# Reordering of the attention chunk pipeline on all four compute engines (step order in the GpSimd, Scalar, Tensor and Vector programs)

A Trainium2 kernel in raw Bass, reviewed for correctness before it was run.

## The reference

~~~python
import numpy as np
import jax
import jax.numpy as jnp
def _softmax(x, axis=-1):
    return jax.nn.softmax(x, axis=axis)
def _gelu(x):
    return jax.nn.gelu(x, approximate=True)
def _silu(x):
    return jax.nn.silu(x)
def _sigmoid(x):
    return jax.nn.sigmoid(x)
def _layernorm(x, axis=-1, eps=1e-05):
    m = jnp.mean(x, axis=axis, keepdims=True)
    v = jnp.var(x, axis=axis, keepdims=True)
    return (x - m) / jnp.sqrt(v + eps)
def _scatter_add(tgt, idx, src, axis=0):
    return tgt.at[idx].add(src)
def _segment_sum(src, seg, n):
    return jax.ops.segment_sum(src, seg, n)
kernel_name = 'mk_prb_d1_jaxref_r4_e9536c'
def setup_inputs(seed: int=0):
    np.random.seed(seed)
    _w = jnp.asarray
    def _L0_attn_setup():
        import jax, jax.numpy as jnp
        import numpy as np
        D_MODEL = 256
        N_HEADS = 16
        D_HEAD = D_MODEL // N_HEADS
        B, T = (2, 512)
        EPS = 1e-05
        key = jax.random.key(seed)
        ks = jax.random.split(key, 5)
        s = 1.0 / np.sqrt(D_MODEL)
        return {'x': jax.random.normal(ks[0], (B, T, D_MODEL), dtype=jnp.float32), 'W_q': jax.random.normal(ks[1], (D_MODEL, D_MODEL), dtype=jnp.float32) * s, 'W_k': jax.random.normal(ks[2], (D_MODEL, D_MODEL), dtype=jnp.float32) * s, 'W_v': jax.random.normal(ks[3], (D_MODEL, D_MODEL), dtype=jnp.float32) * s, 'W_o': jax.random.normal(ks[4], (D_MODEL, D_MODEL), dtype=jnp.float32) * s, 'gn_weight': jnp.ones((D_MODEL,), dtype=jnp.float32), 'gn_bias': jnp.zeros((D_MODEL,), dtype=jnp.float32)}
    _L0_attn_in = _L0_attn_setup()
    def _L0_ffn_setup():
        import jax, jax.numpy as jnp
        import numpy as np
        D, H, O, E, TOPK = (256, 1024, 256, 8, 2)
        B, L = (2, 512)
        ROUTE_SCALE = 1.0
        key = jax.random.key(seed)
        ks = jax.random.split(key, 7)
        gb = float(np.sqrt(6.0 / (E + D)))
        return {'x': jax.random.normal(ks[0], (B, L, D), dtype=jnp.float32), 'gate_w': jax.random.uniform(ks[1], (E, D), jnp.float32, -gb, gb), 'gate_b': jnp.zeros((E,), jnp.float32), 'w1': jax.random.normal(ks[2], (E, D, H), jnp.float32) * 0.02, 'b1': jnp.zeros((E, H), jnp.float32), 'w2': jax.random.normal(ks[3], (E, H, O), jnp.float32) * 0.02, 'b2': jnp.zeros((E, O), jnp.float32)}
    _L0_ffn_in = _L0_ffn_setup()
    _d = {'L0_attn_x': _L0_attn_in['x'], 'L0_attn_W_q': _L0_attn_in['W_q'], 'L0_attn_W_k': _L0_attn_in['W_k'], 'L0_attn_W_v': _L0_attn_in['W_v'], 'L0_attn_W_o': _L0_attn_in['W_o'], 'L0_attn_gn_weight': _L0_attn_in['gn_weight'], 'L0_attn_gn_bias': _L0_attn_in['gn_bias'], 'L0_ffn_gate_w': _L0_ffn_in['gate_w'], 'L0_ffn_gate_b': _L0_ffn_in['gate_b'], 'L0_ffn_w1': _L0_ffn_in['w1'], 'L0_ffn_b1': _L0_ffn_in['b1'], 'L0_ffn_w2': _L0_ffn_in['w2'], 'L0_ffn_b2': _L0_ffn_in['b2']}
    _x0 = _d['L0_attn_x']
    _d['L0_attn_x'] = jax.random.normal(jax.random.fold_in(jax.random.key(seed), 1), (4, 1024, 256), dtype=_x0.dtype)
    del _x0
    return _d
def reference(L0_attn_x, L0_attn_W_q, L0_attn_W_k, L0_attn_W_v, L0_attn_W_o, L0_attn_gn_weight, L0_attn_gn_bias, L0_ffn_gate_w, L0_ffn_gate_b, L0_ffn_w1, L0_ffn_b1, L0_ffn_w2, L0_ffn_b2):
    def _L0_attn_ref(x, W_q, W_k, W_v, W_o, gn_weight, gn_bias):
        import jax, jax.numpy as jnp
        import numpy as np
        D_MODEL = 256
        N_HEADS = 16
        D_HEAD = D_MODEL // N_HEADS
        B, T = (2, 512)
        EPS = 1e-05
        b, t, dm = x.shape
        h, dh = (N_HEADS, D_HEAD)
        gammas = 1.0 - 2.0 ** (-5.0 - jnp.arange(h, dtype=jnp.float32))
        q = (x @ W_q.T).reshape(b, t, h, dh)
        k = (x @ W_k.T).reshape(b, t, h, dh)
        v = (x @ W_v.T).reshape(b, t, h, dh)
        idx = jnp.arange(t)
        diff = idx[:, None] - idx[None, :]
        pow_ = jnp.maximum(diff, 0).astype(jnp.float32)
        decay = jnp.where(diff >= 0, gammas[:, None, None] ** pow_, 0.0)
        scale = jnp.sqrt(jnp.float32(dh))
        attn = jnp.einsum('bihd,bjhd->bhij', q, k) * decay[None] / scale
        y = jnp.einsum('bhij,bjhd->bihd', attn, v)
        mean = y.mean(axis=(1, 3), keepdims=True)
        var = y.var(axis=(1, 3), keepdims=True)
        yn = (y - mean) / jnp.sqrt(var + EPS)
        yn = yn.reshape(b, t, dm) * gn_weight + gn_bias
        return yn @ W_o.T
    def _L0_ffn_ref(x, gate_w, gate_b, w1, b1, w2, b2):
        import jax, jax.numpy as jnp
        import numpy as np
        D, H, O, E, TOPK = (256, 1024, 256, 8, 2)
        B, L = (2, 512)
        ROUTE_SCALE = 1.0
        Bb, Ll, Dd = x.shape
        N = Bb * Ll
        x_flat = x.reshape(N, Dd)
        logits = x_flat @ gate_w.T + gate_b
        probs = jax.nn.softmax(logits * ROUTE_SCALE, axis=-1)
        topk_vals, topk_idx = jax.lax.top_k(probs, TOPK)
        dense_gate = jnp.zeros((N, E), probs.dtype).at[jnp.arange(N)[:, None], topk_idx].set(topk_vals)
        h = jax.nn.relu(jnp.einsum('nd,edh->neh', x_flat, w1) + b1)
        y = jnp.einsum('neh,eho->neo', h, w2) + b2
        out_flat = jnp.einsum('ne,neo->no', dense_gate, y)
        return out_flat.reshape(Bb, Ll, O)
    x = L0_attn_x
    xn = _layernorm(x, axis=-1)
    x = x + _L0_attn_ref(xn, L0_attn_W_q, L0_attn_W_k, L0_attn_W_v, L0_attn_W_o, L0_attn_gn_weight, L0_attn_gn_bias) + _L0_ffn_ref(xn, L0_ffn_gate_w, L0_ffn_gate_b, L0_ffn_w1, L0_ffn_b1, L0_ffn_w2, L0_ffn_b2)
    return x
_drawn_inputs = setup_inputs
def setup_inputs(seed=0):
    import zlib
    import numpy as np
    out = dict(_drawn_inputs(seed))
    spreads = {'L0_attn_gn_weight': (1.0, 0.2),
     'L0_attn_gn_bias': (0.0, 0.1),
     'L0_ffn_gate_b': (0.0, 0.721),
     'L0_ffn_b1': (0.0, 0.474),
     'L0_ffn_b2': (0.0, 0.1)}
    factors = {}
    for name, (base, spread) in spreads.items():
        noise = np.random.default_rng([zlib.crc32(name.encode()), seed]).standard_normal(out[name].shape)
        drawn = base * np.exp(spread * noise) if base else spread * noise
        out[name] = jnp.asarray(drawn.astype(out[name].dtype))
    for name, factor in factors.items():
        out[name] = (out[name] * factor).astype(out[name].dtype)
    return out
~~~

## The kernel before

This version passed the check below.

Parts that the change does not touch are left out, as marked.

~~~python
from contextlib import ExitStack
import numpy as np
import concourse.bass as bass
from concourse import mybir
F32 = mybir.dt.float32
FR = mybir.dt.float32r
BF16 = mybir.dt.bfloat16
I32 = mybir.dt.int32
ALU = mybir.AluOpType
ACT = mybir.ActivationFunctionType
AX = mybir.AxisListType.X
P = 128
B, T, D = 4, 1024, 256
KC = D // P
NT = B * T // P
CB = T // P
H, DH = 16, 16
HP = P // DH
HB = 4
NB = H // HB
QH = 2
QR = QH * DH
E, F = 8, 1024
FC = F // P
SLOT = 256
SJ = SLOT // P
NS = (2 * NT * P - E) // SLOT + E
NK = NT * P // SLOT
EPS = 1e-5
GRP = 4
NG = NT // GRP
BIG = 1e30
W = D + 2
PASSES = ((0, 0), (0, 1), (1, 0))
def constants():
# ... lines 36 to 44 left out
    cols = {
# ... lines 46 to 52 left out
        "slot_rows": np.tile(np.arange(NK) * float(SLOT), (P, 1)),
        "slot_no": np.tile(np.arange(NS) * 1.0, (P, 1)),
        "pair_no": (np.arange(NT)[None, :, None] * P + i[:, None, None]).repeat(2, 2).reshape(P, -1) * 2.0
        + np.tile([0.0, 1.0], NT),
        "spare_no": 2.0 * NT * P + i[:, None] * SJ + np.arange(SJ)[None, :],
        "own_head": (local[:, None] % QH == np.arange(QH)[None, :]) * 1.0,
        "rank_low": np.tile(E - np.arange(E) * 1.0, (P, 1)),
# ... lines 60 to 80 left out
def build(nc, where, x, wq_t, wkv_t, wo_t, gn, gate_t, gate_b, w1, w2, b1, b2, const, out):
    xs_rows = nc.dram_tensor("xs_rows", [NS * SLOT, W], F32).ap()
    pair_rows = nc.dram_tensor("pair_rows", [2 * NT * P + SLOT, D], F32).ap()
# ... lines 84 to 87 left out
    with ExitStack() as ctx:
        def sb(name, shape, dt=F32):
            return ctx.enter_context(nc.sbuf_tensor(name, shape, dt))
        def sem(name):
            return ctx.enter_context(nc.semaphore(name))
# ... lines 93 to 106 left out
        C = {k: cst[:, a:b] for k, (a, b) in where.items()}
# ... lines 108 to 161 left out
        state_r = fr(2, KC * P)
        def v_part(par, part, g0=0, groups=NB):
            return bass.AP(v_wide.tensor, v_wide[:, par, g0, part * DH:part * DH + 1].offset,
                           [list(v_wide.ap[0]), [HB * P, groups], [P + 2 * DH, HB], [1, DH]])
# ... lines 166 to 200 left out
        ps = ctx.enter_context(nc.psum_tensor("ps", [P, 8, 512], F32))
        s = {}
        for name in (
# ... lines 204 to 206 left out
            "route dve_route route_exp route_mask route_psum rows_done route_done tables_done "
            "xc0 xc1 rc0 rc1 xt_psum xt_h xt_l kv_psum q_psum k_f k_h k_l v_f v_h v_l q_f kqt_psum kqt_h kqt_l q_diag "
            "s_psum s_f s_h s_l_pool s_l_dve y_psum across_done u_psum st_t st_f st_h st_l y_f yt_psum y_t y_stats "
            "fence scat0 scat1 r_zero "
            "gn_chain gn_avg_psum gn_var gn_std gn_ab yn_f yn_h yn_l o_psum x_res_in0 x_res_in1 x_res_in2 x_res_in3 "
# ... lines 212 to 218 left out
        def _(sp):
# ... lines 220 to 232 left out
            def tokens_stage(n, par):
                sp.dma_start(x_chunk[par][:], xn[:, bass.ds(n, 1), :].rearrange("p a d -> p (a d)")).then_inc(s[f"xc{par}"], 16)
            def pairs_stage(n, par):
                sp.dma_start(pair_chunk[par][:, :, 0:D], xn[:, bass.ds(n, 1), :].to_broadcast([P, 2, D])).then_inc(s[f"rc{par}"], 16)
                sp.dma_start(pair_chunk[par][:, :, D:W], pair_info[:, bass.ds(n, 1)].rearrange("p a k w -> p (a k) w")).then_inc(s[f"rc{par}"], 16)
                sp.dma_start(row_chunk[par][:], rows2[:, bass.ds(n, 1), :].rearrange("p a d -> p (a d)")).then_inc(s[f"rc{par}"], 16)
            sp.wait_ge(s["ln_xn"], 1)
            tokens_stage(0, 0)
            tokens_stage(1, 1)
            sp.wait_ge(s["spare"], 1)
            with sp.Fori(0, NS) as sl:
                sp.dma_start(xs_slots[bass.ds(sl, 1)].rearrange("a p d -> (a p) d"),
                             spare_rows[:].rearrange("p j d -> p (j d)")).then_inc(s["spare_rows_out"], 16)
            sp.wait_ge(s["rows_done"], 2)
# ... lines 247 to 262 left out
            def expert(sl):
                return bass.ds(sp.value_load(expert_of[0:1, bass.ds(sl, 1)], min_val=0, max_val=E - 1), 1)
            def slot_load(sl, par):
                e = expert(sl)
# ... lines 267 to 274 left out
                sp.dma_start(xs[:, par].rearrange("p j d -> p (j d)"),
                             xs_slots[bass.ds(sl, 1)].rearrange("a p d -> (a p) d")).then_inc(s[f"xs_in{par}"], 16)
            def bias_load(sl, par):
                e = expert(sl)
# ... lines 279 to 282 left out
            bias_load(0, 0)
            sp.wait_ge(s["s_l_pool"], NB // 2 * NT)
            sp.wait_ge(s["s_l_dve"], NB // 2 * NT)
            slot_load(1, 1)
            def slot_step(sl, par):
# ... lines 288 to 315 left out
        def _(pool):
            nc.gpsimd.memset(spare_rows[:], 0.0).then_inc(s["zeroed"], 1)
            nc.gpsimd.memset(state_r.bitcast(F32), 0.0).then_inc(s["r_zero"], 1)
            nc.gpsimd.memset(v_wide.bitcast(F32), 0.0).then_inc(s["r_zero"], 1)
            pool.wait_ge(s["consts_in"], 16)
            pool.wait_ge(s["zeroed"], 1)
            nc.gpsimd.tensor_copy(spare_rows[:, :, D:D + 1], C["spare_no"].unsqueeze(2)).then_inc(s["spare"], 1)
            for n, dst in enumerate((wq, wkv, wo)):
                pool.wait_ge(s["w_split_h"], n + 1)
                flat = dst[:].rearrange("p s k n -> p s (k n)")
                nc.gpsimd.tensor_tensor(flat[:, 1], w_raw[n], flat[:, 0].bitcast(F32), ALU.subtract).then_inc(s["w_split_l"], 1)
            pool.wait_ge(s["spare_rows_out"], 16 * NS)
            def chunk_scatter(n, par):
                wait(pool, s["fence"], n)
                pool.wait_ge(s[f"rc{par}"], (n - par) * 24 + 48)
                nc.gpsimd.tensor_tensor(fence_out[:, 0:1], eps_col[:], eps_col[:], ALU.add).then_inc(s["fence"], 1)
                for k in range(2):
                    nc.gpsimd.indirect_dma_start(
                        xs_rows, bass.IndirectOffsetOnAxis(ap=row_chunk[par][:, k:k + 1], axis=0),
                        pair_chunk[par][:, k, :], None).then_inc(s[f"scat{par}"], 16)
            def score_low(i, par, g):
                pool.wait_ge(s["s_h"], NB * i + g + 1)
                wait(pool, s["y_psum"], i - 1)
                nc.gpsimd.tensor_tensor(s_r[:, par, 1, g], s_f[:, g],
                                        s_r[:, par, 0, g].bitcast(F32), ALU.subtract).then_inc(s["s_l_pool"], 1)
            def step(i, par):
                n, np_ = i + 1, 1 - par
                if within(i, NT):
                    score_low(i, par, 0)
                if within(i, NT):
                    score_low(i, par, 2)
                if within(n, NT):
                    pool.wait_ge(s["k_h"], n + 1)
                    nc.gpsimd.tensor_tensor(k_r[:, np_, 1], kq_f[:, np_, 0:D], k_r[:, np_, 0].bitcast(F32), ALU.subtract).then_inc(s["k_l"], 1)
                if within(i - 1, NT):
                    pool.wait_ge(s["st_h"], i)
                    nc.gpsimd.tensor_tensor(state_r[:, 1], state_f.rearrange("p c i -> p (c i)"),
                                            state_r[:, 0].bitcast(F32), ALU.subtract).then_inc(s["st_l"], 1)
                if within(i + 2, NT):
                    chunk_scatter(i + 2, par)
            run_steps(pool, -2, NT, 4, 28, step)
            def w1_low(sl, par):
                pool.wait_ge(s["w1_h"], sl + 1)
                nc.gpsimd.tensor_tensor(w1_r[par][:, 1], w1_raw[par], w1_r[par][:, 0].bitcast(F32), ALU.subtract).then_inc(s["w1_l"], 1)
            def rows_scatter(sl, par):
                pool.wait_ge(s["ys_sb"], sl + 1)
                wait(pool, s["fence"], NT + sl)
                nc.gpsimd.tensor_tensor(fence_out[:, 0:1], eps_col[:], eps_col[:], ALU.add).then_inc(s["fence"], 1)
                for j in range(SJ):
                    nc.gpsimd.indirect_dma_start(
                        pair_rows, bass.IndirectOffsetOnAxis(ap=pair_slot[:, par, j:j + 1], axis=0),
                        ys[:, j * D:(j + 1) * D], None).then_inc(s["pairs_out"], 16)
            def slot_step(sl, par):
                if within(sl + 1, NS):
                    w1_low(sl + 1, 1 - par)
                if within(sl - 1, NS):
                    rows_scatter(sl - 1, 1 - par)
            w1_low(0, 0)
            step(NT, NT % 2)
            run_steps(pool, 0, NS + 1, 2, NS - 1, slot_step)
# ... lines 376 to 379 left out
        def _(act):
# ... lines 381 to 383 left out
            def ln_copies(g, par):
                wait(act, s["ln_logit_psum"], g - 1)
                for k in range(KC):
                    act.wait_ge(s["ln_t_psum"], KC * g + k + 1)
                    nc.scalar.activation(x_grp_t[:, par, k], ps[:, 2 * par + k, :], ACT.Copy).then_inc(s["ln_t_sb"], 1)
                act.wait_ge(s["ln_xg"], g + 1)
                nc.scalar.activation(xn[:, bass.ds(g * GRP, GRP), :], x_grp[:, par], ACT.Copy).then_inc(s["ln_xn"], 1)
            def ln_logit_copy(g, par):
                act.wait_ge(s["ln_logit_psum"], g + 1)
                wait(act, s["ln_back_psum"], g - 1)
                nc.scalar.activation(logit_t[:, par], ps[0:E, 4 + par, :], ACT.Copy).then_inc(s["ln_logit_t"], 1)
            def step(g, par):
                if within(g + 1, NG):
# ... lines 397 to 401 left out
            def proj_weight_high(n):
                dst, name = ((wq, "wq_in"), (wkv, "wkv_in"), (wo, "wo_in"))[n]
                act.wait_ge(s[name], 16)
                nc.scalar.activation(dst[:].rearrange("p s k n -> p s (k n)")[:, 0], w_raw[n], ACT.Copy).then_inc(s["w_split_h"], 1)
            for g in range(-1, NG + 1):
                step(g, g % 2)
                if g >= NG - 3 and g < NG:
                    proj_weight_high(g - (NG - 3))
            def w_high(k, sl, par):
                raw, parts_ = ((w1_raw, w1_r), (w2_raw, w2_r))[k]
                act.wait_ge(s[f"w{k + 1}_in{par}"], (sl - par) * 8 + 16)
                wait(act, s["ys_psum"] if k else s["h_psum"], sl - 1 if k else FC // 2 * (sl - 1))
                nc.scalar.activation(parts_[par][:, 0], raw[par], ACT.Copy).then_inc(s[f"w{k + 1}_h"], 1)
            def score_high(i, par, g):
                act.wait_ge(s["s_f"], NB * i + g + 1)
                wait(act, s["y_psum"], i - 1)
                nc.scalar.activation(s_r[:, par, 0, g], s_f[:, g], ACT.Copy).then_inc(s["s_h"], 1)
            def chunk(i, par):
                n, np_ = i + 1, 1 - par
                if within(n, NT):
                    act.wait_ge(s["kqt_psum"], n + 1)
                    wait(act, s["across_done"], n - 1)
                    nc.scalar.activation(kq_t[:, np_, :, 0], ps[:, 5, :].rearrange("p (w n) -> p w n", w=2), ACT.Copy).then_inc(s["kqt_h"], 1)
                if within(i, NT):
                    score_high(i, par, 0)
                if within(i, NT):
                    score_high(i, par, 1)
                if within(i + 2, NT):
                    m = i + 2
                    act.wait_ge(s["xt_psum"], m + 1)
                    wait(act, s["q_psum"], m - 1)
                    nc.scalar.activation(xt[:, par, 0], ps[:, 4, 0:256], ACT.Copy).then_inc(s["xt_h"], 1)
                if isinstance(i, int) and i == -2:
                    act.wait_ge(s["r_zero"], 2)
                    act.wait_ge(s["route"], 1)
                    nc.scalar.activation(rt[2], rt[1], ACT.Exp).then_inc(s["route_exp"], 1)
                if within(n, NT):
                    act.wait_ge(s["kqt_l"], n + 1)
                    wait(act, s["s_psum"], NB * (n - 1))
                    for o in range(QH):
                        nc.scalar.activation(q_diag[:, np_, :, :, o * P:(o + 1) * P], kq_t[:, np_, 1].rearrange("p s (c i) -> p s c i", c=KC),
                                             ACT.Copy, scale=C["own_head"][:, o:o + 1]).then_inc(s["q_diag"], 1)
                if within(i, NT):
                    score_high(i, par, 2)
                if within(i, NT):
                    score_high(i, par, 3)
                if isinstance(i, int) and i == NT - 1:
                    w_high(0, 0, 0)
                if within(n, NT):
                    act.wait_ge(s["k_f"], n + 1)
                    wait(act, s["u_psum"], n - 1)
                    nc.scalar.activation(k_r[:, np_, 0], kq_f[:, np_, 0:D], ACT.Copy).then_inc(s["k_h"], 1)
                if within(i - 1, NT):
                    act.wait_ge(s["st_f"], i + 1)
                    act.wait_ge(s["across_done"], i)
                    nc.scalar.activation(state_r[:, 0], state_f.rearrange("p c i -> p (c i)"), ACT.Copy).then_inc(s["st_h"], 1)
                if within(n, NT):
                    act.wait_ge(s["v_f"], n + 1)
                    wait(act, s["y_psum"], n - 1)
                    nc.scalar.activation(v_part(np_, 0), v_f[:, np_].rearrange("p (g h d) -> p g h d", g=NB, h=HB), ACT.Copy).then_inc(s["v_h"], 1)
                if within(i - 2, NT):
                    m = i - 2
                    act.wait_ge(s["yt_psum"], m + 1)
                    nc.scalar.activation(y_t[:, bass.ds(m, 1)].rearrange("p a c i -> p (a c i)"), ps[:, 6, 0:256], ACT.Copy).then_inc(s["y_t"], 1)
                if within(i + 2, NT):
                    m = i + 2
                    act.wait_ge(s["k_f"], m + 1)
                    wait(act, s["v_l"], m - 1)
                    nc.scalar.activation(v_f[:, par], ps[:, 4, D:2 * D], ACT.Copy).then_inc(s["v_f"], 1)
            run_steps(act, -2, NT, 4, 28, chunk)
            def xs_high(sl, par):
                act.wait_ge(s["xst_psum"], sl + 1)
                wait(act, s["h_psum"], FC // 2 * sl)
                nc.scalar.activation(xs_r[:, 0], ps[:, par, :], ACT.Copy).then_inc(s["xst_h"], 1)
            def hidden(sl, par, hp):
                m = sl * (FC // 2) + hp
                act.wait_ge(s["h_psum"], m + 1)
                wait(act, s["h_l"], m - 3)
                for o in range(2):
                    last = nc.scalar.activation(h_f[hp][:, o * SLOT:(o + 1) * SLOT], ps[:, 2 + hp, o * SLOT:(o + 1) * SLOT], ACT.Relu,
                                                bias=b1_slot[:, par, 2 * hp + o:2 * hp + o + 1])
                last.then_inc(s["h_f"], 1)
            def hidden_high(sl, hp):
                act.wait_ge(s["h_f"], sl * (FC // 2) + hp + 1)
                wait(act, s["ys_psum"], sl)
                nc.scalar.activation(h_r[:, 0, hp * 2 * SLOT:(hp + 1) * 2 * SLOT], h_f[hp], ACT.Copy).then_inc(s["h_h"], 1)
            def slot_step(sl, par):
                if within(sl + 1, NS):
                    w_high(0, sl + 1, 1 - par)
                act.wait_ge(s[f"bias_in{par}"], (sl - par) * 16 + 32)
                hidden(sl, par, 0)
# ... lines 493 to 496 left out
                if within(sl + 1, NS):
                    xs_high(sl + 1, 1 - par)
                    w_high(1, sl + 1, 1 - par)
            act.wait_ge(s["across_done"], NT)
            w_high(1, 0, 0)
            xs_high(0, 0)
            chunk(NT, NT % 2)
# ... lines 504 to 514 left out
            def norm_half(hb, par):
                for c in range(KC):
                    nc.scalar.activation(y_t[:, hb * 4:hb * 4 + 4, c], y_t[:, hb * 4:hb * 4 + 4, c], ACT.Identity,
                                         scale=scale[:, hb:hb + 1, c], bias=shift[:, hb:hb + 1, c]).then_inc(s["yn_f"], 1)
                act.wait_ge(s["yn_f"], hb * 2 + 2)
                wait(act, s["o_psum"], hb - 1)
                nc.scalar.activation(yn_r[:, par, 0].rearrange("p c (t i) -> p t c i", t=4), y_t[:, hb * 4:hb * 4 + 4],
                                     ACT.Copy).then_inc(s["yn_h"], 1)
            for hb in range(2 * B):
                norm_half(hb, hb % 2)
        @block.tensor
        def _(pe):
            pe.wait_ge(s["consts_in"], 16)
            pe.wait_ge(s["small_in"], 32)
            def parts(out_ap, lhs, rhs, start, stop, **kw):
                for n, (a, b) in enumerate(PASSES):
                    last = pe.matmul(out_ap, lhs(a), rhs(b), start=start and n == 0, stop=stop and n == 2, **kw)
                return last
            def ln_transposes(g, par):
# ... lines 534 to 560 left out
            def x_transposes(n, par):
                pe.wait_ge(s[f"xc{par}"], (n - par) * 8 + 16)
                wait(pe, s["v_f"], n)
                for k in range(KC):
                    last = pe.transpose(ps[:, 4, k * P:(k + 1) * P], x_chunk[par][:, k * P:(k + 1) * P], ident)
                last.then_inc(s["xt_psum"], 1)
            def key_value_projection(n, par):
                pe.wait_ge(s["xt_h"], n + 1)
                pe.wait_ge(s["xt_l"], n + 1)
                for m, (a, b) in enumerate(PASSES):
                    for k in range(KC):
                        last = pe.matmul(ps[:, 4, :], xt[:, par, a, k * P:(k + 1) * P], wkv[:, b, k, :],
                                         start=(m == 0 and k == 0), stop=(m == 2 and k == KC - 1))
                last.then_inc(s["kv_psum"], 1)
            def query_projection(n, par):
                wait(pe, s["kqt_h"], n)
                wait(pe, s["kqt_l"], n)
                for m, (a, b) in enumerate(PASSES):
                    for k in range(KC):
                        last = pe.matmul(ps[:, 5, 0:D], xt[:, par, a, k * P:(k + 1) * P], wq[:, b, k, :],
                                         start=(m == 0 and k == 0), stop=(m == 2 and k == KC - 1))
                last.then_inc(s["q_psum"], 1)
            def kq_transposes(n, par):
                pe.wait_ge(s["k_f"], n + 1)
                pe.wait_ge(s["q_f"], n + 1)
                for c in range(2 * KC):
                    last = pe.transpose(ps[:, 5, c * P:(c + 1) * P], kq_f[:, par, c * P:(c + 1) * P], ident)
                last.then_inc(s["kqt_psum"], 1)
            def scores(n, par):
# ... lines 590 to 592 left out
                for c in range(KC):
                    for m, (a, b) in enumerate(PASSES):
                        for g in range(NB):
                            rows = slice(g * QR, (g + 1) * QR)
                            if c == 0 and m == 0:
                                wait(pe, s["s_f"], NB * (n - 1) + g + 1 if not isinstance(n, int) or n > 0 else 0)
                            last = pe.matmul(ps[:, g, c * QH * P:(c + 1) * QH * P], kq_t[rows, par, 0, a, c * P:(c + 1) * P],
                                             q_diag[rows, par, b, c], start=(m == 0), stop=(m == 2))
                            if c == KC - 1 and m == 2:
                                last.then_inc(s["s_psum"], 1)
            def across(n, par):
                wait(pe, s["st_h"], n)
                wait(pe, s["st_l"], n)
                wait(pe, s["y_f"], n)
                y_bank = ps[:, 7, :].rearrange("p (h s d) -> p h s d", h=H, s=2)
                for c in range(KC):
                    heads = y_bank[:, c * HP:(c + 1) * HP]
                    both = state_r[:, :, c * P:(c + 1) * P].rearrange("p s (h d) -> p h s d", h=HP)
                    pe.matmul(heads, kq_t[:, par, 1, 0, c * P:(c + 1) * P], both, start=(c == 0), stop=False, skip_group_check=True)
                    last = pe.matmul(heads[:, :, 0], kq_t[:, par, 1, 1, c * P:(c + 1) * P], state_r[:, 0, c * P:(c + 1) * P],
                                     start=False, stop=False, skip_group_check=True)
                last.then_inc(s["across_done"], 1)
            def inside(n, par):
                pe.wait_ge(s["s_h"], NB * (n + 1))
                pe.wait_ge(s["s_l_pool"], 2 * (n + 1))
                pe.wait_ge(s["s_l_dve"], 2 * (n + 1))
                for h in range(H):
                    g, col = h % HP // QH, (h // HP * QH + h % QH) * P
                    for a in range(2):
                        last = pe.matmul(ps[:, 7, h // HB * P:(h // HB + 1) * P],
                                         s_r[:, par, a, g, col:col + P],
                                         v_wide[:, par, h // HB, h % HB * P:(h % HB + 1) * P], start=False,
                                         stop=(h == H - 1 and a == 1), skip_group_check=True)
                last.then_inc(s["y_psum"], 1)
            def state_sums(n, par):
                pe.wait_ge(s["k_h"], n + 1)
                pe.wait_ge(s["k_l"], n + 1)
                pe.wait_ge(s["v_h"], n + 1)
                pe.wait_ge(s["v_l"], n + 1)
                wait(pe, s["y_t"], n - 1)
                for c in range(KC):
                    last = parts(ps[:, 6, 256 + c * P:256 + (c + 1) * P], lambda a: k_r[:, par, a, c * P:(c + 1) * P],
                                 lambda b: v_part(par, b, c * HP // HB, HP // HB), c == 0, c == KC - 1, skip_group_check=True)
                last.then_inc(s["u_psum"], 1)
            def y_transposes(n, par):
                pe.wait_ge(s["y_f"], n + 1)
                wait(pe, s["y_t"], n)
                pe.wait_ge(s["st_t"], min(n + 2, NT) if isinstance(n, int) else n + 2)
                for c in range(KC):
                    last = pe.transpose(ps[:, 6, c * P:(c + 1) * P], y_f[:, par, c * P:(c + 1) * P], ident)
                last.then_inc(s["yt_psum"], 1)
            def chunk(i, par):
                if within(i + 1, NT):
                    kq_transposes(i + 1, 1 - par)
                if within(i, NT):
                    scores(i, par)
                if within(i + 2, NT):
                    x_transposes(i + 2, par)
                if within(i - 1, NT):
                    state_sums(i - 1, 1 - par)
                if within(i - 1, NT):
                    inside(i - 1, 1 - par)
                if within(i - 2, NT):
                    y_transposes(i - 2, par)
                if within(i + 2, NT):
                    key_value_projection(i + 2, par)
                if within(i + 2, NT):
                    query_projection(i + 2, par)
                if within(i, NT):
                    across(i, par)
            pe.wait_ge(s["ln_logit"], NG)
            x_transposes(0, 0)
            pe.wait_ge(s["w_split_h"], 3)
            pe.wait_ge(s["w_split_l"], 3)
            key_value_projection(0, 0)
            query_projection(0, 0)
            pe.wait_ge(s["route_mask"], 1)
            pe.wait_ge(s["tables_done"], 3)
            for k in range(2):
                last = pe.matmul(ps[:, 6 + k, 0:NT * E], token_sets[:, k], mask_bf[:], start=True, stop=True)
            last.then_inc(s["route_psum"], 1)
            chunk(-1, 1)
            pe.wait_ge(s["rows_done"], 2)
            pe.wait_ge(s["r_zero"], 2)
            run_steps(pe, 0, NT, 4, 28, chunk)
# ... lines 678 to 685 left out
            def layer1(sl, par):
# ... lines 687 to 690 left out
                for hp in range(FC // 2):
                    wait(pe, s["h_f"], (sl - 1) * (FC // 2) + hp + 1 if not isinstance(sl, int) or sl else 0)
                    for o in range(2):
                        for m, (a, b) in enumerate(PASSES):
                            for k in range(KC):
                                at = k * F + (2 * hp + o) * P
                                last = pe.matmul(ps[:, 2 + hp, o * SLOT:(o + 1) * SLOT], w1_r[par][:, a, at:at + P],
                                                 xs_r[:, b, k * SLOT:(k + 1) * SLOT],
                                                 start=(m == 0 and k == 0), stop=(m == 2 and k == KC - 1))
                    last.then_inc(s["h_psum"], 1)
            def layer2(sl, par):
# ... lines 702 to 704 left out
                for hc in range(FC):
                    if hc % 2 == 0:
                        pe.wait_ge(s["h_l"], sl * (FC // 2) + hc // 2 + 1)
                    for j in range(SJ):
                        at = hc * SLOT + j * P
                        last = parts(ps[:, 6 + par, j * D:(j + 1) * D], lambda a: h_r[:, a, at:at + P],
                                     lambda b: w2_r[par][:, b, hc * D:(hc + 1) * D], hc == 0 and j == 0, hc == FC - 1, skip_group_check=True)
                last.then_inc(s["ys_psum"], 1)
            def slot_step(sl, par):
# ... lines 714 to 716 left out
                layer2(sl, par)
            pe.wait_ge(s["s_f"], NT * NB)
            slot_transposes(0, 0)
            chunk(NT, NT % 2)
# ... lines 721 to 730 left out
            def out_half(hb, par):
# ... lines 732 to 734 left out
                for t in range(4):
                    for m, (a, b) in enumerate(PASSES):
                        for k in range(KC):
                            last = pe.matmul(ps[:, par * 2 + t // 2, t % 2 * D:(t % 2 + 1) * D], yn_r[:, par, a, k, t * P:(t + 1) * P], wo[:, b, k, :],
                                             start=(m == 0 and k == 0 and t % 2 == 0), stop=(m == 2 and k == KC - 1), skip_group_check=True)
                last.then_inc(s["o_psum"], 1)
            run_steps(pe, 0, 2 * B, 2, 2 * B, out_half)
        @block.vector
        def _(dve):
# ... lines 744 to 763 left out
            def ln_logit(g, par):
                dve.wait_ge(s["small_in"], 32)
                dve.wait_ge(s["ln_back_psum"], g + 1)
                nc.vector.tensor_tensor(logits[:, bass.ds(g * GRP, GRP), :], ps[:, 6 + par, 0:GRP * E].rearrange("p (t e) -> p t e", t=GRP),
                                        gate_bias[:].unsqueeze(1).to_broadcast([P, GRP, E]), ALU.add).then_inc(s["ln_logit"], 1)
            def ln_step(g, par):
# ... lines 770 to 788 left out
            V = nc.vector
# ... lines 790 to 847 left out
            def experts_of_slots():
# ... lines 849 to 852 left out
                V.tensor_copy(expert_of[:], slot_expert[:]).then_inc(s["route_done"], 1)
            def tokens_low(m, par):
                dve.wait_ge(s["xt_h"], m + 1)
                wait(dve, s["q_psum"], m - 1)
                V.tensor_tensor(xt[:, par, 1], ps[:, 4, 0:256], xt[:, par, 0].bitcast(F32), ALU.subtract).then_inc(s["xt_l"], 1)
            def keys(m, par):
                dve.wait_ge(s["kv_psum"], m + 1)
                wait(dve, s["k_l"], m - 1)
                wait(dve, s["kqt_psum"], m - 1)
                V.tensor_tensor(kq_f[:, par, 0:D], ps[:, 4, 0:D], C["tab_k"], ALU.mult).then_inc(s["k_f"], 1)
            def queries(m, par):
                dve.wait_ge(s["q_psum"], m + 1)
                V.tensor_tensor(kq_f[:, par, D:2 * D], ps[:, 5, 0:D], C["tab_q"], ALU.mult).then_inc(s["q_f"], 1)
            def transposed_low(n, par):
                dve.wait_ge(s["kqt_h"], n + 1)
                wait(dve, s["across_done"], n - 1)
                V.tensor_tensor(kq_t[:, par, :, 1], ps[:, 5, :].rearrange("p (w n) -> p w n", w=2),
                                kq_t[:, par, :, 0].bitcast(F32), ALU.subtract).then_inc(s["kqt_l"], 1)
            def values_low(n, par):
                dve.wait_ge(s["v_h"], n + 1)
                V.tensor_tensor(v_part(par, 1), v_f[:, par].rearrange("p (g h d) -> p g h d", g=NB, h=HB),
                                v_part(par, 0).bitcast(F32), ALU.subtract).then_inc(s["v_l"], 1)
            def score_low(i, par, g):
                dve.wait_ge(s["s_h"], NB * i + g + 1)
                wait(dve, s["y_psum"], i - 1)
                V.tensor_tensor(s_r[:, par, 1, g], s_f[:, g], s_r[:, par, 0, g].bitcast(F32), ALU.subtract).then_inc(s["s_l_dve"], 1)
            def masked_scores(i, g):
                dve.wait_ge(s["s_psum"], NB * i + g + 1)
                low = s["s_l_pool"] if g % 2 == 0 else s["s_l_dve"]
                wait(dve, low, 2 * (i - 1) + g // 2 + 1 if not isinstance(i, int) or i > 0 else 0)
                V.tensor_tensor(s_f[:, g].rearrange("p (h i) -> p h i", h=HB), ps[:, g, :].rearrange("p (h i) -> p h i", h=HB),
                                C["causal"].unsqueeze(1).to_broadcast([P, HB, P]), ALU.mult).then_inc(s["s_f"], 1)
            def state_sum(m):
                dve.wait_ge(s["u_psum"], m + 1)
                dve.wait_ge(s["st_f"], m + 1)
                V.tensor_tensor(state_t, ps[:, 6, 256:512].rearrange("p (c i) -> p c i", c=KC), state_f, ALU.add).then_inc(s["st_t"], 1)
            def new_state(m):
                dve.wait_ge(s["st_t"], m + 1)
                wait(dve, s["st_h"], m)
                wait(dve, s["st_l"], m)
                V.scalar_tensor_tensor(state_f, state_t, C["keep"][:, bass.ds(m + 1, 1)], decay, ALU.mult, ALU.mult).then_inc(s["st_f"], 1)
            def output_stats(m):
                dve.wait_ge(s["y_t"], m + 1)
                for c in range(KC):
                    V.bn_stats(y_stats[:, c, bass.ds(m, 1)].rearrange("p a k -> p (a k)"),
                               y_t[:, bass.ds(m, 1), c].rearrange("p a i -> p (a i)")).then_inc(s["y_stats"], 1)
            def output_sum(m, par):
                dve.wait_ge(s["y_psum"], m + 1)
                wait(dve, s["yt_psum"], m - 1)
                V.tensor_reduce(y_f[:, par].rearrange("p (h d) -> p h d", h=H),
                                ps[:, 7, :].rearrange("p (h s d) -> p h d s", h=H, s=2), AX, ALU.add).then_inc(s["y_f"], 1)
            def chunk(i, par):
                if within(i + 1, NT):
                    transposed_low(i + 1, 1 - par)
                if within(i, NT):
                    masked_scores(i, 0)
                if within(i, NT):
                    masked_scores(i, 1)
                if within(i, NT):
                    masked_scores(i, 2)
                if within(i, NT):
                    masked_scores(i, 3)
                if within(i + 2, NT):
                    tokens_low(i + 2, par)
                if within(i, NT):
                    score_low(i, par, 1)
                if within(i - 1, NT):
                    state_sum(i - 1)
                if within(i - 1, NT):
                    new_state(i - 1)
                if within(i, NT):
                    score_low(i, par, 3)
                if within(i - 3, NT):
                    output_stats(i - 3)
                if within(i - 1, NT):
                    output_sum(i - 1, 1 - par)
                if within(i + 1, NT):
                    values_low(i + 1, 1 - par)
                if within(i + 2, NT):
                    keys(i + 2, par)
                if within(i + 2, NT):
                    queries(i + 2, par)
            shifted_logits()
            tokens_low(0, 0)
            first_expert()
            second_expert()
            keys(0, 0)
            queries(0, 0)
            slots_of_experts()
            transposed_low(0, 0)
            gate_values()
            tokens_low(1, 1)
            rows_of_tokens()
            values_low(0, 0)
            keys(1, 1)
            queries(1, 1)
            experts_of_slots()
            dve.wait_ge(s["ln_xn"], NG)
            V.memset(state_f, 0.0).then_inc(s["st_f"], 1)
            run_steps(dve, 0, NT, 4, 28, chunk)
            def xs_low(sl, par):
                dve.wait_ge(s["xst_h"], sl + 1)
                wait(dve, s["h_psum"], FC // 2 * sl)
                V.tensor_tensor(xs_r[:, 1], ps[:, par, :], xs_r[:, 0].bitcast(F32), ALU.subtract).then_inc(s["xst_l"], 1)
# ... lines 957 to 991 left out
            chunk(NT + 2, NT % 2)
            dve.wait_ge(s["u_psum"], NT)
            w2_low(0, 0)
            slot_step(0, 0)
# ... lines 996 to 1025 left out
            def low_half(hb, par):
                dve.wait_ge(s["yn_h"], hb + 1)
                wait(dve, s["o_psum"], hb - 1)
                V.tensor_tensor(yn_r[:, par, 1].rearrange("p c (t i) -> p t c i", t=4), y_t[:, hb * 4:hb * 4 + 4],
                                yn_r[:, par, 0].bitcast(F32).rearrange("p c (t i) -> p t c i", t=4), ALU.subtract).then_inc(s["yn_l"], 1)
            def out_half(hb, par):
# ... lines 1032 to 1044 left out
def kernel(L0_attn_x, L0_attn_W_q, L0_attn_W_k, L0_attn_W_v, L0_attn_W_o, L0_attn_gn_weight, L0_attn_gn_bias,
# ... lines 1046 to 1067 left out
    args = {k: nc.dram_tensor(k, v.shape, mybir.dt.from_np(v.dtype), kind="ExternalInput").ap() for k, v in arrays.items()}
    out = nc.dram_tensor("out", (B, T, D), F32, kind="ExternalOutput").ap()
# ... lines 1070 to 1073 left out
~~~

## The change

The change reorders the per-chunk work of the attention pipeline so that the recurrent state path starts each trip. State sums, the state update and the key split come first, and score splitting is spread between them. The transposes of finished outputs move ahead of the `inside` matmuls. On the Scalar and Vector engines the value work moves to the end of the trip, so that neither engine idles on the projection. Buffers, arithmetic and semaphore targets stay the same; only the issue order inside `chunk` and `step` differs.

~~~diff
--- before.py
+++ after.py
@@ -339,19 +339,19 @@
                 nc.gpsimd.tensor_tensor(s_r[:, par, 1, g], s_f[:, g],
                                         s_r[:, par, 0, g].bitcast(F32), ALU.subtract).then_inc(s["s_l_pool"], 1)
             def step(i, par):
                 n, np_ = i + 1, 1 - par
-                if within(i, NT):
-                    score_low(i, par, 0)
-                if within(i, NT):
-                    score_low(i, par, 2)
                 if within(n, NT):
                     pool.wait_ge(s["k_h"], n + 1)
                     nc.gpsimd.tensor_tensor(k_r[:, np_, 1], kq_f[:, np_, 0:D], k_r[:, np_, 0].bitcast(F32), ALU.subtract).then_inc(s["k_l"], 1)
+                if within(i, NT):
+                    score_low(i, par, 0)
                 if within(i - 1, NT):
                     pool.wait_ge(s["st_h"], i)
                     nc.gpsimd.tensor_tensor(state_r[:, 1], state_f.rearrange("p c i -> p (c i)"),
                                             state_r[:, 0].bitcast(F32), ALU.subtract).then_inc(s["st_l"], 1)
+                if within(i, NT):
+                    score_low(i, par, 2)
                 if within(i + 2, NT):
                     chunk_scatter(i + 2, par)
             run_steps(pool, -2, NT, 4, 28, step)
             def w1_low(sl, par):
@@ -421,12 +421,12 @@
                 if within(n, NT):
                     act.wait_ge(s["kqt_psum"], n + 1)
                     wait(act, s["across_done"], n - 1)
                     nc.scalar.activation(kq_t[:, np_, :, 0], ps[:, 5, :].rearrange("p (w n) -> p w n", w=2), ACT.Copy).then_inc(s["kqt_h"], 1)
-                if within(i, NT):
-                    score_high(i, par, 0)
-                if within(i, NT):
-                    score_high(i, par, 1)
+                if within(n, NT):
+                    act.wait_ge(s["k_f"], n + 1)
+                    wait(act, s["u_psum"], n - 1)
+                    nc.scalar.activation(k_r[:, np_, 0], kq_f[:, np_, 0:D], ACT.Copy).then_inc(s["k_h"], 1)
                 if within(i + 2, NT):
                     m = i + 2
                     act.wait_ge(s["xt_psum"], m + 1)
                     wait(act, s["q_psum"], m - 1)
@@ -434,41 +434,41 @@
                 if isinstance(i, int) and i == -2:
                     act.wait_ge(s["r_zero"], 2)
                     act.wait_ge(s["route"], 1)
                     nc.scalar.activation(rt[2], rt[1], ACT.Exp).then_inc(s["route_exp"], 1)
+                if within(i, NT):
+                    score_high(i, par, 0)
+                if within(i - 1, NT):
+                    act.wait_ge(s["st_f"], i + 1)
+                    act.wait_ge(s["across_done"], i)
+                    nc.scalar.activation(state_r[:, 0], state_f.rearrange("p c i -> p (c i)"), ACT.Copy).then_inc(s["st_h"], 1)
+                if within(i, NT):
+                    score_high(i, par, 1)
+                if within(i, NT):
+                    score_high(i, par, 2)
+                if within(i - 2, NT):
+                    m = i - 2
+                    act.wait_ge(s["yt_psum"], m + 1)
+                    nc.scalar.activation(y_t[:, bass.ds(m, 1)].rearrange("p a c i -> p (a c i)"), ps[:, 6, 0:256], ACT.Copy).then_inc(s["y_t"], 1)
+                if within(i, NT):
+                    score_high(i, par, 3)
+                if isinstance(i, int) and i == NT - 1:
+                    w_high(0, 0, 0)
                 if within(n, NT):
                     act.wait_ge(s["kqt_l"], n + 1)
                     wait(act, s["s_psum"], NB * (n - 1))
                     for o in range(QH):
                         nc.scalar.activation(q_diag[:, np_, :, :, o * P:(o + 1) * P], kq_t[:, np_, 1].rearrange("p s (c i) -> p s c i", c=KC),
                                              ACT.Copy, scale=C["own_head"][:, o:o + 1]).then_inc(s["q_diag"], 1)
-                if within(i, NT):
-                    score_high(i, par, 2)
-                if within(i, NT):
-                    score_high(i, par, 3)
-                if isinstance(i, int) and i == NT - 1:
-                    w_high(0, 0, 0)
-                if within(n, NT):
-                    act.wait_ge(s["k_f"], n + 1)
-                    wait(act, s["u_psum"], n - 1)
-                    nc.scalar.activation(k_r[:, np_, 0], kq_f[:, np_, 0:D], ACT.Copy).then_inc(s["k_h"], 1)
-                if within(i - 1, NT):
-                    act.wait_ge(s["st_f"], i + 1)
-                    act.wait_ge(s["across_done"], i)
-                    nc.scalar.activation(state_r[:, 0], state_f.rearrange("p c i -> p (c i)"), ACT.Copy).then_inc(s["st_h"], 1)
-                if within(n, NT):
-                    act.wait_ge(s["v_f"], n + 1)
-                    wait(act, s["y_psum"], n - 1)
-                    nc.scalar.activation(v_part(np_, 0), v_f[:, np_].rearrange("p (g h d) -> p g h d", g=NB, h=HB), ACT.Copy).then_inc(s["v_h"], 1)
-                if within(i - 2, NT):
-                    m = i - 2
-                    act.wait_ge(s["yt_psum"], m + 1)
-                    nc.scalar.activation(y_t[:, bass.ds(m, 1)].rearrange("p a c i -> p (a c i)"), ps[:, 6, 0:256], ACT.Copy).then_inc(s["y_t"], 1)
                 if within(i + 2, NT):
                     m = i + 2
                     act.wait_ge(s["k_f"], m + 1)
                     wait(act, s["v_l"], m - 1)
                     nc.scalar.activation(v_f[:, par], ps[:, 4, D:2 * D], ACT.Copy).then_inc(s["v_f"], 1)
+                if within(n, NT):
+                    act.wait_ge(s["v_f"], n + 1)
+                    wait(act, s["y_psum"], n - 1)
+                    nc.scalar.activation(v_part(np_, 0), v_f[:, np_].rearrange("p (g h d) -> p g h d", g=NB, h=HB), ACT.Copy).then_inc(s["v_h"], 1)
             run_steps(act, -2, NT, 4, 28, chunk)
             def xs_high(sl, par):
                 act.wait_ge(s["xst_psum"], sl + 1)
                 wait(act, s["h_psum"], FC // 2 * sl)
@@ -641,20 +641,20 @@
                 for c in range(KC):
                     last = pe.transpose(ps[:, 6, c * P:(c + 1) * P], y_f[:, par, c * P:(c + 1) * P], ident)
                 last.then_inc(s["yt_psum"], 1)
             def chunk(i, par):
+                if within(i - 1, NT):
+                    state_sums(i - 1, 1 - par)
                 if within(i + 1, NT):
                     kq_transposes(i + 1, 1 - par)
                 if within(i, NT):
                     scores(i, par)
                 if within(i + 2, NT):
                     x_transposes(i + 2, par)
-                if within(i - 1, NT):
-                    state_sums(i - 1, 1 - par)
+                if within(i - 2, NT):
+                    y_transposes(i - 2, par)
                 if within(i - 1, NT):
                     inside(i - 1, 1 - par)
-                if within(i - 2, NT):
-                    y_transposes(i - 2, par)
                 if within(i + 2, NT):
                     key_value_projection(i + 2, par)
                 if within(i + 2, NT):
                     query_projection(i + 2, par)
@@ -901,38 +901,38 @@
                 wait(dve, s["yt_psum"], m - 1)
                 V.tensor_reduce(y_f[:, par].rearrange("p (h d) -> p h d", h=H),
                                 ps[:, 7, :].rearrange("p (h s d) -> p h d s", h=H, s=2), AX, ALU.add).then_inc(s["y_f"], 1)
             def chunk(i, par):
-                if within(i + 1, NT):
-                    transposed_low(i + 1, 1 - par)
-                if within(i, NT):
-                    masked_scores(i, 0)
-                if within(i, NT):
-                    masked_scores(i, 1)
-                if within(i, NT):
-                    masked_scores(i, 2)
-                if within(i, NT):
-                    masked_scores(i, 3)
-                if within(i + 2, NT):
-                    tokens_low(i + 2, par)
-                if within(i, NT):
-                    score_low(i, par, 1)
                 if within(i - 1, NT):
                     state_sum(i - 1)
                 if within(i - 1, NT):
                     new_state(i - 1)
                 if within(i, NT):
-                    score_low(i, par, 3)
+                    masked_scores(i, 0)
+                if within(i + 1, NT):
+                    transposed_low(i + 1, 1 - par)
+                if within(i, NT):
+                    masked_scores(i, 1)
+                if within(i, NT):
+                    masked_scores(i, 2)
+                if within(i + 2, NT):
+                    tokens_low(i + 2, par)
+                if within(i, NT):
+                    masked_scores(i, 3)
+                if within(i - 1, NT):
+                    output_sum(i - 1, 1 - par)
                 if within(i - 3, NT):
                     output_stats(i - 3)
-                if within(i - 1, NT):
-                    output_sum(i - 1, 1 - par)
-                if within(i + 1, NT):
-                    values_low(i + 1, 1 - par)
                 if within(i + 2, NT):
                     keys(i + 2, par)
                 if within(i + 2, NT):
                     queries(i + 2, par)
+                if within(i, NT):
+                    score_low(i, par, 1)
+                if within(i + 1, NT):
+                    values_low(i + 1, 1 - par)
+                if within(i, NT):
+                    score_low(i, par, 3)
             shifted_logits()
             tokens_low(0, 0)
             first_expert()
             second_expert()
~~~

## The check

The check is the build for the chip, then a run in the instruction-level simulator with its race detector on. The run must end, and the outputs must be finite and agree with the reference within bounds. The ways it can end:

A. it passes
B. a data race: two accesses to the same memory (SBUF, PSUM or DRAM) that nothing orders, a PSUM bank conflict among them
C. a semaphore race: a wait that different increments can meet, or an increment or clear that is not ordered with a wait and can change what the wait sees
D. deadlock or hang: instructions wait on each other for ever, whether the build finds the cycle, the simulator stops, or the run times out
E. NaN or inf turns up in an output or on the way
F. wrong values: finite, but they differ from the reference by more than the check allows
G. a read of memory that was never written or still holds another tile's data, or an access out of bounds
H. the build refuses the kernel: no space, an operand or instruction that the hardware rules do not allow, or a check of the builder such as low-precision accumulation
I. the chip stops the program with an error

## The review, before the run

No operand, shape, dtype or wait value changes. The risk is orderings that the old program order supplied, and new wait cycles between in-order engines.

**PSUM bank 6.** `state_sums(i-1)` now opens the PE trip. It overwrites columns 256:512, which DVE reads in `state_sum(i-2)`.
- That read is finished. `across(i-1)`, at the end of the previous trip, waits for `st_h` to reach i-1, and that implies `st_f`, `new_state(i-2)` and `st_t`. This also covers i=2, where no `y_transposes` has run.
- The Scalar read of 0:256 is covered by `wait(pe, s["y_t"], n - 1)`.
- `y_transposes(i-2)` still follows `state_sums(i-1)` and waits for `st_t` >= i. Safe.

**Bank 7.** `across(i)` waits for `y_f` >= i. Nothing else writes the bank before `inside(i)` in the next trip. Safe.

**Banks 4 and 5.** `x_transposes` waits for `v_f`, which implies `k_f`. `query_projection` waits for `kqt_h` and `kqt_l`, and `kq_transposes` for `k_f` and `q_f`. Safe.

**SBUF reuse.**
- `k_r`: `k_h` waits for `u_psum` >= n-1. Safe.
- `v_wide`: `v_h` waits for `y_psum` >= n-1, and `state_sums(n-2)` still precedes `inside(n-2)` on PE. `inside` has no `v_h`/`v_l` wait of its own, but `state_sums` of the same chunk still comes earlier. Safe.
- `s_f`, `s_r`, `state_f`, `state_r`, `kq_t`, `q_diag` and `xt` keep their waits. `s_l_pool` and `s_l_dve` still receive two increments per chunk in group order. Safe.

**Steady state, trip i.**
- PE reaches `inside(i-1)` on products of trip i-1 plus `st_t` >= i, which DVE now supplies first.
- The Scalar engine's `v_f(i+2)` waits for `k_f` >= i+3, from DVE `keys(i+2)`.
- Scalar `v_h(i+1)` follows, then DVE `values_low(i+1)`. The new DVE `chunk` puts `keys` before `values_low`, so the two engines agree and no cycle exists.

**Prologue.** This is the place that deserves the least trust. DVE does not run `chunk(-2)` or `chunk(-1)`. It uses a hand-written sequence, which the diff leaves alone: `tokens_low(1, 1)`, `rows_of_tokens()`, `values_low(0, 0)`, `keys(1, 1)`, `queries(1, 1)`. The Scalar engine does run those trips, through `run_steps(act, -2, NT, 4, 28, chunk)`, so it takes the new order there.

Scalar trip i=-1 (n=0, m=1):
- `kqt_h(0)`, `k_h(0)`, `xt_h(1)` and both `q_diag(0)` halves can all complete. DVE has already run `transposed_low(0, 0)`, and PE can run `x_transposes(1)` once `v_f` is 1.
- Next comes the `v_f` block with `act.wait_ge(s["k_f"], m + 1)`, so `k_f` >= 2. Only `keys(0, 0)` has run, so `k_f` is 1. The second increment comes from `keys(1, 1)`.
- Only after that comes the `v_h` block for n=0, which makes the first `v_h` increment.

DVE at the same moment is in `values_low(0, 0)`, which begins `dve.wait_ge(s["v_h"], n + 1)`, so `v_h` >= 1. `keys(1, 1)` stands behind it in the same in-order stream.

The Scalar engine therefore waits for `keys(1, 1)`, while DVE waits for the `v_h` that the Scalar engine would issue next. `keys` is the only producer of `k_f` shown, and the Scalar `chunk` the only producer of `v_h`; no other engine breaks the cycle. In the old Scalar order `v_h(0)` preceded `v_f(1)`, which matched the prologue. PE then stalls in `chunk(0)`: `kq_transposes(1)` needs `k_f` >= 2.

**Numerics and build.** The same instructions with the same operands; nothing new to refuse, and no uninitialised read before the stall.

Chances: A 2%, B 2%, C 1%, D 93%, E 0.5%, F 0.5%, G 0.5%, H 0.5%, I 0%.

Forecast: D

## The result

The version deadlocked.

~~~text
DeadlockException: Deadlock detected!
simulate(): machine quiescent with 24 timeline(s) still parked — deadlock:
  core 0 I-100: parked on SemWait { wait: SyncWait { sync_type: semaphore, id: 142, ant_name: Some("xt_psum"), wait_mode: sem_ge_imm, wait_value: Some(3), wait_reg: None }, receive_overhead_ns: 0 }
  core 0 I-1047: parked on SemWait { wait: SyncWait { sync_type: semaphore, id: 147, ant_name: Some("k_f"), wait_mode: sem_ge_imm, wait_value: Some(2), wait_reg: None }, receive_overhead_ns: 8 }
  core 0 I-1049: parked on DeviceAcquire { device: Engine { engine: Activation, component: WAIT_STAGE }, role: OTHER, parts: DeviceParts { mask: 65535, mode: 0 } }
  core 0 I-1051: parked on DeviceAcquire { device: Engine { engine: Activation, component: WAIT_STAGE }, role: OTHER, parts: DeviceParts { mask: 65535, mode: 0 } }
  core 0 I-1053: parked on DeviceAcquire { device: Engine { engine: Activation, component: WAIT_STAGE }, role: OTHER, parts: DeviceParts { mask: 65535, mode: 0 } }
  core 0 I-1055: parked on DeviceAcquire { device: Engine { engine: Activation, component: WAIT_STAGE }, role: OTHER, parts: DeviceParts { mask: 65535, mode: 0 } }
  core 0 I-1919: parked on SemWait { wait: SyncWait { sync_type: semaphore, id: 147, ant_name: Some("k_f"), wait_mode: sem_ge_imm, wait_value: Some(2), wait_reg: None }, receive_overhead_ns: 12 }
  core 0 I-4100: parked on SemWait { wait: SyncWait { sync_type: semaphore, id: 151, ant_name: Some("v_h"), wait_mode: sem_ge_imm, wait_value: Some(1), wait_reg: None }, receive_overhead_ns: 7 }
  core 0 I-4102: parked on DeviceAcquire { device: Engine { engine: DVE, component: WAIT_STAGE }, role: OTHER, parts: DeviceParts { mask: 65535, mode: 0 } }
  core 0 I-4104: parked on DeviceAcquire { device: Engine { engine: DVE, component: WAIT_STAGE }, role: OTHER, parts: DeviceParts { mask: 65535, mode: 0 } }
  core 0 I-4105: parked on DeviceAcquire { device: Engine { engine: DVE, component: WAIT_STAGE }, role: OTHER, parts: DeviceParts { mask: 65535, mode: 0 } }
  core 0 I-4107: parked on DeviceAcquire { device: Engine { engine: DVE, component: WAIT_STAGE }, role: OTHER, parts: DeviceParts { mask: 65535, mode: 0 } }
  core 0 I-4109: parked on DeviceAcquire { device: Engine { engine: DVE, component: WAIT_STAGE }, role: OTHER, parts: DeviceParts { mask: 65535, mode: 0 } }
  core 0 I-4111: parked on DeviceAcquire { device: Engine { engine: DVE, component: WAIT_STAGE }, role: OTHER, parts: DeviceParts { mask: 65535, mode: 0 } }
[cut]
~~~

## The repair

A later version passed the same check. Against the failing version:

~~~diff
--- before.py
+++ after.py
@@ -453,27 +453,27 @@
                     score_high(i, par, 3)
                 if isinstance(i, int) and i == NT - 1:
                     w_high(0, 0, 0)
                 if within(n, NT):
                     act.wait_ge(s["kqt_l"], n + 1)
                     wait(act, s["s_psum"], NB * (n - 1))
                     for o in range(QH):
                         nc.scalar.activation(q_diag[:, np_, :, :, o * P:(o + 1) * P], kq_t[:, np_, 1].rearrange("p s (c i) -> p s c i", c=KC),
                                              ACT.Copy, scale=C["own_head"][:, o:o + 1]).then_inc(s["q_diag"], 1)
+                if within(n, NT):
+                    act.wait_ge(s["v_f"], n + 1)
+                    wait(act, s["y_psum"], n - 1)
+                    nc.scalar.activation(v_part(np_, 0), v_f[:, np_].rearrange("p (g h d) -> p g h d", g=NB, h=HB), ACT.Copy).then_inc(s["v_h"], 1)
                 if within(i + 2, NT):
                     m = i + 2
                     act.wait_ge(s["k_f"], m + 1)
                     wait(act, s["v_l"], m - 1)
                     nc.scalar.activation(v_f[:, par], ps[:, 4, D:2 * D], ACT.Copy).then_inc(s["v_f"], 1)
-                if within(n, NT):
-                    act.wait_ge(s["v_f"], n + 1)
-                    wait(act, s["y_psum"], n - 1)
-                    nc.scalar.activation(v_part(np_, 0), v_f[:, np_].rearrange("p (g h d) -> p g h d", g=NB, h=HB), ACT.Copy).then_inc(s["v_h"], 1)
             run_steps(act, -2, NT, 4, 28, chunk)
             def xs_high(sl, par):
                 act.wait_ge(s["xst_psum"], sl + 1)
                 wait(act, s["h_psum"], FC // 2 * sl)
                 nc.scalar.activation(xs_r[:, 0], ps[:, par, :], ACT.Copy).then_inc(s["xst_h"], 1)
             def hidden(sl, par, hp):
                 m = sl * (FC // 2) + hp
                 act.wait_ge(s["h_psum"], m + 1)
                 wait(act, s["h_l"], m - 3)
~~~

## Which parts matter

Each of these was run through the same check:

- only the part of the repair at lines 462 to 462 (from `if within(i + 2, NT):`) of the failing version: failed with a data race ("RaceCondition: Single-core race (core 0) / WRITE(arena_r) without proper synchronization with prior op WRITE(arena_r) which is Activation instruction #64, but this WRITE is only synchronized with Activation instructions through #57. / Prior Instruction I-1071 : ACT Activation wait:S[v_f]>=2 out=[dt.float32r@arena_r_set+3072:[[22016, 128], [512, 4], [160, 4], [1, 16]]] in=[dt.float32@arena_f_set+1280:[[12352, 128], [1, 256]], 0, 1, 0] func=ActivationFunctionType.Copy  update:S[v_h]++1")
- only the part of the repair at lines 467 to 470 (from `if within(n, NT):`) of the failing version: deadlocked, as before

## Why

**The fault.** The change reversed two blocks at the end of the Scalar engine's `chunk`. It left the Vector engine's hand-written prologue in the old order.

**Scalar order, trip i = -1** (n = 0, m = 1):
- First comes the `v_f` block, `act.wait_ge(s["k_f"], m + 1)`, which needs `k_f` >= 2.
- Behind it comes the `v_h` block for n = 0, which makes the first `v_h` increment. Its own wait, `v_f` >= 1, is already met by trip -2.

**Vector order, prologue:**
- `values_low(0, 0)` begins with `dve.wait_ge(s["v_h"], n + 1)`, which needs `v_h` >= 1.
- Behind it comes `keys(1, 1)`, which makes the second `k_f` increment. Only `keys(0, 0)` has run, so `k_f` is 1.

The Scalar engine stops on `k_f`, whose next increment stands behind `values_low(0, 0)`. DVE stops on `v_h`, whose first increment stands behind the Scalar wait. Both streams run in order, so neither moves. The old Scalar order had `v_h` before `v_f`, which matched the prologue.

**The message.**
- I-4100 on `v_h` >= 1, followed by entries for the DVE wait stage, is `values_low(0, 0)`.
- I-1047 on `k_f` >= 2, followed by Activation wait-stage entries, fits the Scalar `v_f` block.
- I-1919, also on `k_f` >= 2, is by elimination PE's `kq_transposes(1)`, the first step of `chunk(0)` there.
- I-100 waits for `xt_psum` >= 3. `x_transposes(2)` stands behind `kq_transposes(1)` on PE, so this is a consequence. Its owner is in lines left out; the sync engine restaging tokens is a guess.

**The repair.** It puts the `v_h` block back in front of the `v_f` block on the Scalar engine. `v_h` reaches 1 after `v_f` >= 1, DVE passes `values_low(0, 0)` and runs `keys(1, 1)`, and `k_f` reaches 2. This breaks the cycle itself, so it is a cure.

**The two parts alone.**
- *Added block only.* The run got past the deadlock and failed with a race, so the added block is what removes the cycle. The `v_h` block now stands twice per trip. The prior instruction, I-1071, waits for `v_f` >= 2, which is n = 1, trip 0, and its output pattern `[512, 4], [160, 4], [1, 16]` is that of `v_part`. The other write is most likely the second copy of the same trip, though the tool does not print it. In trip -1 the copies are ordered through DVE: `values_low(0, 0)` precedes `keys(1, 1)`. In trip 0 DVE's `chunk(0)` runs `keys(2)` before `values_low(1)`, so the second copy's passage through `k_f` proves nothing about the first.
- *Deleted block only.* No `v_h` increment remains among the lines shown, so the run deadlocks as before.

The deletion is therefore needed only because the block must not be there twice; the repair is one move.

**Not involved.** The repair keeps every other reordering of the change, on GpSimd, PE and DVE and in the rest of the Scalar `chunk`, and that version passed. `keys` before `values_low` in the DVE `chunk` is harmless in the loop.

**Not settled.** Moving `keys(1, 1)` and `queries(1, 1)` ahead of `values_low(0, 0)` in the prologue would break the same cycle by the code shown. Not run.

## On a chip

Yes, a chip would hang too: each engine would wait for an increment queued behind the other's own wait, and the run would end in a timeout. The Trainium skill's page "TensorE: Matmul & The Clock Gate" calls the Scalar and Vector queues strict FIFO, and its page "Debugging Trainium Hangs" lists unsatisfiable semaphore waits as a cause of hangs. No chip run is shown.

## The review in hindsight

The review was right in both letter and mechanism. The step that decided it was to notice that DVE runs no `chunk(-2)` or `chunk(-1)` but a hand-written sequence left alone by the diff, while the Scalar engine takes the new order in those trips. It then put numbers on trip -1: `k_f` at 1 against a wait for 2, and `v_h` at 0 against a wait for 1.

The steady-state check had found the two engines in agreement, and stopping there would have given a pass. The run's parked waits on `k_f` >= 2 and `v_h` >= 1 match the two it named, and its prediction that PE stalls in `kq_transposes(1)` fits the second `k_f` >= 2 entry. No real flaw shows in it.

## What to carry to other kernels

When the step order of a pipelined loop changes on one engine, compare it with every copy of that order on the other engines, hand-written prologues and epilogues included, not only with the loop body. For the first trips, write down each semaphore's value and see which instruction in the partner's stream stands in front of the increment being waited for. A move must also be made whole: here a block left in both places turned the deadlock into a data race, and a block left in neither deadlocked again.
